# A change to a kernel

A Trainium2 kernel in Tile. Each change is traced through the code before it is run; then its result is given, and at the end why.

## The inputs

From the reference program:

~~~python
kernel_name = 'mk_sandwich_d1_jaxref_r4_0ae248'
_drawn_inputs = setup_inputs
def setup_inputs(seed: int=0):
    np.random.seed(seed)
    _w = jnp.asarray
    def _L0_attn_setup():
        import jax, jax.numpy as jnp
        import numpy as np
        B, S, D = (4, 512, 256)
        H, K = (16, 64)
        EPS = 0.001
        key = jax.random.key(seed)
        ks = jax.random.split(key, 11)
        s = 0.02
        return {'x': jax.random.normal(ks[0], (B, S, D), jnp.float32), 'Wq': jax.random.normal(ks[1], (D, H, K), jnp.float32) * s, 'bq': jnp.zeros((H, K), jnp.float32), 'Wk': jax.random.normal(ks[2], (D, H, K), jnp.float32) * s, 'bk': jnp.zeros((H, K), jnp.float32), 'Wv': jax.random.normal(ks[3], (D, H, K), jnp.float32) * s, 'bv': jnp.zeros((H, K), jnp.float32), 'Wo': jax.random.normal(ks[4], (H, K, D), jnp.float32) * s, 'bo': jnp.zeros((D,), jnp.float32), 'gamma': jnp.ones((D,), jnp.float32), 'beta': jnp.zeros((D,), jnp.float32)}
    _L0_attn_in = _L0_attn_setup()
    def _L0_ffn_setup():
        import jax, jax.numpy as jnp
        import numpy as np
        DIM = 256
        HIDDEN = 768
        SCALE = 1.0 / 127.0
        def _dequant(w_int, dtype):
            return w_int.astype(dtype) * jnp.asarray(SCALE, dtype)
        key = jax.random.key(seed)
        k_x, k_g, k_u, k_d = jax.random.split(key, 4)
        x = jax.random.normal(k_x, (4, 512, DIM), dtype=jnp.float32)
        w_gate = jax.random.randint(k_g, (HIDDEN, DIM), -127, 128, dtype=jnp.int32)
        w_up = jax.random.randint(k_u, (HIDDEN, DIM), -127, 128, dtype=jnp.int32)
        w_down = jax.random.randint(k_d, (DIM, HIDDEN), -127, 128, dtype=jnp.int32)
        return {'x': x, 'w_gate': w_gate, 'w_up': w_up, 'w_down': w_down}
    _L0_ffn_in = _L0_ffn_setup()
    _d = {'L0_attn_x': _L0_attn_in['x'], 'L0_attn_Wq': _L0_attn_in['Wq'], 'L0_attn_bq': _L0_attn_in['bq'], 'L0_attn_Wk': _L0_attn_in['Wk'], 'L0_attn_bk': _L0_attn_in['bk'], 'L0_attn_Wv': _L0_attn_in['Wv'], 'L0_attn_bv': _L0_attn_in['bv'], 'L0_attn_Wo': _L0_attn_in['Wo'], 'L0_attn_bo': _L0_attn_in['bo'], 'L0_attn_gamma': _L0_attn_in['gamma'], 'L0_attn_beta': _L0_attn_in['beta'], 'L0_ffn_w_gate': _L0_ffn_in['w_gate'], 'L0_ffn_w_up': _L0_ffn_in['w_up'], 'L0_ffn_w_down': _L0_ffn_in['w_down']}
    _x0 = _d['L0_attn_x']
    _d['L0_attn_x'] = jax.random.normal(jax.random.fold_in(jax.random.key(seed), 1), (2, 2048, 256), dtype=_x0.dtype)
    del _x0
    return _d
def setup_inputs(seed=0):
    import zlib
    import numpy as np
    out = dict(_drawn_inputs(seed))
    spreads = {'L0_attn_bq': (0.0, 0.8),
     'L0_attn_bk': (0.0, 2.0),
     'L0_attn_bv': (0.0, 0.349),
     'L0_attn_bo': (0.0, 0.1),
     'L0_attn_gamma': (1.0, 0.2),
     'L0_attn_beta': (0.0, 0.1)}
    factors = {'L0_attn_Wq': 8.0, 'L0_attn_Wk': 8.0, 'L0_attn_Wv': 8.0}
    for name, (base, spread) in spreads.items():
        noise = np.random.default_rng([zlib.crc32(name.encode()), seed]).standard_normal(out[name].shape)
        drawn = base * np.exp(spread * noise) if base else spread * noise
        out[name] = jnp.asarray(drawn.astype(out[name].dtype))
    for name, factor in factors.items():
        out[name] = (out[name] * factor).astype(out[name].dtype)
    return out
~~~

## The kernel

This version passes the check below.

~~~python
from contextlib import ExitStack
import concourse.bass as bass
import concourse.tile as tile
from concourse import mybir
from concourse.masks import make_identity
from concourse._compat import with_exitstack
F32 = mybir.dt.float32
F32R = mybir.dt.float32r
I32 = mybir.dt.int32
AF = mybir.ActivationFunctionType
ALU = mybir.AluOpType
AX = mybir.AxisListType
PSUM = bass.MemoryType.PSUM
P = 128
LN_EPS = 1e-5
ATTN_EPS = 1e-3
WSCALE = 1.0 / 127.0
@with_exitstack
def kernel_body(
    ctx: ExitStack,
    tc: tile.TileContext,
    x: bass.AP,
    Wq: bass.AP,
    bq: bass.AP,
    Wk: bass.AP,
    bk: bass.AP,
    Wv: bass.AP,
    bv: bass.AP,
    Wo: bass.AP,
    bo: bass.AP,
    gamma: bass.AP,
    beta: bass.AP,
    w_gate: bass.AP,
    w_up: bass.AP,
    w_down: bass.AP,
    out: bass.AP,
):
    nc = tc.nc
    B, S, D = x.shape
    H, K = Wq.shape[1:]
    HID = w_gate.shape[0]
    DC = D // P
    NT = S // P
    NP = H // 2
    QB = 512
    NQ = S // QB
    QT = QB // P
    HC = HID // P
    TB = 512
    TT = TB // P
    NC = S // TB
    QSCALE = float(K) ** -0.5
    assert K == 64 and DC == 2 and NT == 16 and NQ == 4 and NP % 2 == 0
    const = ctx.enter_context(tc.tile_pool(name="const", bufs=1))
    small = {}
    st = ctx.enter_context(tc.tile_pool(name="st", bufs=2))
    dram = ctx.enter_context(tc.tile_pool(name="dram", bufs=1, space=bass.MemoryType.DRAM))
    ident = const.tile([P, P], F32, name="ident")
    make_identity(nc, ident)
    ones = const.tile([P, K], F32, name="ones")
    nc.vector.memset(ones, 1.0)
    attn_dram = dram.tile([B, NC, P, TT, D], F32, name="attn_dram")
    x1_dram = dram.tile([B, NC, P, TT, D], F32, name="x1_dram")
    xT_dram = dram.tile([B, NC, P, 2, DC, TB], F32, name="xT_dram")
    wg_dram = dram.tile([P, 2, DC, HID], F32, name="wg_dram")
    wu_dram = dram.tile([P, 2, DC, HID], F32, name="wu_dram")
    wd_dram = dram.tile([P, 2, HC, D], F32, name="wd_dram")
    mvx = [const.tile([P, NT, 2], F32, name=f"mvx{b}") for b in range(B)]
    rsx = [const.tile([P, NT], F32, name=f"rsx{b}") for b in range(B)]
    nbx = [const.tile([P, NT], F32, name=f"nbx{b}") for b in range(B)]
    small["pool"] = st
    def f32(t):
        return t.bitcast(F32)
    def ln_stats(src_tiles, mv, t0):
        for i, s in enumerate(src_tiles):
            bs = small["pool"].tile([P, 6], F32, tag="bs", name="bs")
            nc.vector.bn_stats(out=bs, in_=s)
            nc.vector.bn_aggr(out=mv[:, t0 + i, :], in_=bs)
    def ln_rstd(rs, nb, mv, n, eps, eng=None, bank=None):
        eng = eng or nc.vector
        def temp(k, name, dtype=F32):
            if bank is not None and name not in ("ng", "ny"):
                return bank[:, k * n : (k + 1) * n]
            return small["pool"].tile([P, n], dtype, tag=f"{name}{n}", name=name, bufs=2)
        v = temp(0, "nv")
        eng.tensor_scalar(v, mv[:, :, 1], eps, None, ALU.add)
        g = temp(1, "ng", I32)
        eng.tensor_scalar(g, v.bitcast(I32), -0.5, 1597463007.0, ALU.mult, ALU.add)
        def stt(out, a, s, b, op0):
            if eng is nc.vector:
                eng.scalar_tensor_tensor(out, a, s, b, op0, ALU.mult)
            else:
                eng.tensor_scalar(a, a, s, None, op0)
                eng.tensor_tensor(out, a, b, ALU.mult)
        h = temp(2, "nh")
        eng.tensor_scalar(h, v, -0.5, None, ALU.mult)
        y = g.bitcast(F32)
        for i in range(3):
            t = temp(3, "nt")
            eng.tensor_tensor(t, h, y, ALU.mult)
            t2 = temp(4, "nu")
            eng.tensor_tensor(t2, t, y, ALU.mult)
            d = rs if i == 2 else temp(5, "ny")
            stt(d, t2, 1.5, y, ALU.add)
            y = d
        stt(nb, mv[:, :, 0], -1.0, rs, ALU.mult)
    def ln_apply(dst, src, rstd, nbias):
        nc.scalar.activation(dst, src, AF.Identity, bias=nbias, scale=rstd)
    def x_like(ap, b, c):
        return ap[b, c * TB : (c + 1) * TB, :].rearrange("(t p) d -> p t d", p=P)
    def x_chunk(b, c):
        return x_like(x, b, c)
    def rows(ap, n):
        return ap.unsqueeze(1).to_broadcast([P, n, D])
    aw = ctx.enter_context(tc.tile_pool(name="aw", bufs=1))
    kp = ctx.enter_context(tc.tile_pool(name="kp", bufs=6))
    op = ctx.enter_context(tc.tile_pool(name="op", bufs=1))
    sp = ctx.enter_context(tc.tile_pool(name="sp", bufs=2))
    hd = ctx.enter_context(tc.tile_pool(name="hd", bufs=1))
    banks = {}
    def bank():
        return banks["pool"].tile([P, 512], F32, tag="x", name="misc")
    def double():
        return banks["t"].tile([P, 2, 512], F32, tag="t", name="t")
    gamma_bc = aw.tile([P, D], F32, name="gamma_bc")
    nc.gpsimd.dma_start(out=gamma_bc, in_=gamma.partition_broadcast(P))
    beta_bc = aw.tile([P, D], F32, name="beta_bc")
    nc.gpsimd.dma_start(out=beta_bc, in_=beta.partition_broadcast(P))
    bo_bc = aw.tile([P, D], F32, name="bo_bc")
    nc.gpsimd.dma_start(out=bo_bc, in_=bo.partition_broadcast(P))
    bq_sb = aw.tile([P, NP], F32, name="bq_sb")
    nc.gpsimd.dma_start(out=bq_sb, in_=bq.rearrange("(g t) k -> (t k) g", t=2))
    bk_sb = aw.tile([P, NP], F32, name="bk_sb")
    nc.gpsimd.dma_start(out=bk_sb, in_=bk.rearrange("(g t) k -> (t k) g", t=2))
    xh = aw.tile([P, DC, S], F32R, tag="xh", name="xh")
    xl = aw.tile([P, DC, S], F32R, tag="xl", name="xl")
    acc = aw.tile([P, NT, D], F32, name="acc")
    wo, accs, pvs, raws, ctxs, sums, invs = ({} for _ in range(7))
    def split(dst, src):
        nc.scalar.copy(dst[:, 0], src)
        nc.vector.tensor_tensor(dst[:, 1], src, f32(dst[:, 0]), ALU.subtract)
    def half(e):
        return slice(e * K, (e + 1) * K)
    def sum_up(u, ps):
        for e in range(2):
            nc.tensor.matmul(ps[half(e), :], ones, accs[u][:, e, :], start=True, stop=True)
        accs.pop(u)
    def sum_rows(u, row):
        few = op.tile([P, 2, QT], F32, tag="few", name="few")
        for e in range(2):
            for i in range(QT):
                nc.sync.dma_start(
                    out=few[:, e, i : i + 1],
                    in_=row[e * K : e * K + 1, i * P : (i + 1) * P].rearrange(
                        "o (q n) -> o q n", n=1
                    ),
                )
        sums[u] = few
    def first_half(u, w):
        ps = pvs.pop(u)
        r = op.tile([P, 2, QB], F32, tag="rr", name="rr")
        if w is None:
            nc.scalar.copy(r[:, 0, :], ps[:, 0, :])
        else:
            nc.scalar.copy(r, ps)
            sum_rows(w, r[:, 1, :])
        raws[u] = r[:, 0, :]
    def cs_item(u):
        f = op.tile([P, QB], F32, tag="cf", name="cf")
        nc.vector.tensor_tensor(f, pvs.pop(u)[:, 0, :], raws.pop(u), ALU.add)
        t = op.tile([P, 2, QB], F32R, tag="cs", name="cs", bufs=2)
        nc.scalar.copy(t[:, 0], f)
        nc.gpsimd.tensor_tensor(t[:, 1], f, f32(t[:, 0]), ALU.subtract)
        ctxs[u] = t
    def inv_item(u):
        t = op.tile([P, 2, QT], F32, tag="rc", name="rc")
        nc.vector.reciprocal(t, sums.pop(u))
        invs[u] = t
    def wo_half(u, n):
        b, p, c = u
        t, w, inv = ctxs[u], wo[b, p], invs[u]
        both = double() if "t" in banks else None
        ps = [both[:, e, :] if both is not None else end_bank() for e in range(2)]
        for i in range(2):
            s = slice((2 * n + i) * P, (2 * n + i + 1) * P)
            for k, (ci, wi) in enumerate(((0, 0), (0, 1), (1, 0))):
                for e in range(2):
                    nc.tensor.matmul(
                        ps[e][:, i * D : (i + 1) * D],
                        t[half(e), ci, s],
                        w[half(e), wi, :],
                        start=k == 0,
                        stop=k == 2,
                    )
        for e in range(2):
            for i in range(2):
                q = 2 * n + i
                a = acc[:, TT * c + q, :]
                nc.vector.scalar_tensor_tensor(
                    a, ps[e][:, i * D : (i + 1) * D], inv[:, e, q : q + 1], a, ALU.mult, ALU.add
                )
        if n == 1:
            ctxs.pop(u), invs.pop(u)
            if p == NP - 1 and (b == 0 or c == 0):
                nc.sync.dma_start(
                    out=attn_dram[b, c], in_=acc[:, TT * c : TT * (c + 1), :]
                )
    def head_job(b, c, eng=None):
        def norm(dst, src, eps):
            mv = st.tile([P, TT, 2], F32, tag="mvh", name="mvh")
            ln_stats([src[:, i, :] for i in range(TT)], mv, 0)
            rs = st.tile([P, TT], F32, tag="rsh", name="rsh")
            nb = st.tile([P, TT], F32, tag="nbh", name="nbh")
            ln_rstd(rs, nb, mv, TT, eps, eng)
            yield "R"
            for i in range(TT):
                ln_apply(dst[:, i, :], src[:, i, :], rs[:, i : i + 1], nb[:, i : i + 1])
        def tile(tag, name):
            return hd.tile([P, TT, D], F32, tag=tag, name=name)
        x0 = tile("hx", "hx")
        nc.sync.dma_start(out=x0, in_=x_chunk(b, c))
        y = tile("hy", "hy")
        nc.sync.dma_start(out=y, in_=attn_dram[b, c])
        yield "R"
        yield from norm(y, y, ATTN_EPS)
        nc.gpsimd.tensor_tensor(y, y, rows(gamma_bc, TT), ALU.mult)
        nc.gpsimd.tensor_tensor(y, y, rows(beta_bc, TT), ALU.add)
        yield "R"
        yield from norm(y, y, LN_EPS)
        nc.gpsimd.tensor_tensor(x0, x0, y, ALU.add)
        nc.sync.dma_start(out=x1_dram[b, c], in_=x0)
        yield "R"
        yield from norm(y, x0, LN_EPS)
        yield "F"
        ps = double()
        for dc in range(DC):
            for i in range(TT):
                nc.tensor.transpose(
                    ps[:, dc, i * P : (i + 1) * P], y[:, i, dc * P : (dc + 1) * P], ident
                )
        for dc in range(DC):
            t = tile(("ht", "hy")[dc], "hn").rearrange("p (w i) d -> p w (i d)", w=2)
            t = t.bitcast(F32R)
            split(t, ps[:, dc, :])
            for w in range(2):
                nc.sync.dma_start(out=xT_dram[b, c, :, w, dc, :], in_=f32(t[:, w, :]))
    def prep_jobs():
        jobs = []
        def piece(w, dst, o, i0):
            src = hd.tile([P, TT, D], F32, tag="hx", name="wi")[:, 0, :].bitcast(I32)
            nc.sync.dma_start(out=src, in_=w[o * P : (o + 1) * P, i0 * P : (i0 + 2) * P])
            yield "R"
            f = hd.tile([P, TT, D], F32, tag="hy", name="wf")[:, 0, :]
            nc.scalar.copy(f, src)
            yield "F"
            yield "F"
            ps = double()[:, 0, :]
            for i in range(2):
                nc.tensor.transpose(ps[:, i * P : (i + 1) * P], f[:, i * P : (i + 1) * P], ident)
            t = hd.tile([P, TT, D], F32, tag="ht", name="wt")[:, :2, :].bitcast(F32R)
            split(t, ps[:, : 2 * P])
            for k in range(2):
                nc.sync.dma_start(
                    out=dst[:, k, i0 : i0 + 2, o * P : (o + 1) * P],
                    in_=f32(t[:, k, :]).rearrange("p (i n) -> p i n", i=2),
                )
        for w, dst, no, ni in (
            (w_gate, wg_dram, HC, DC),
            (w_up, wu_dram, HC, DC),
            (w_down, wd_dram, DC, HC),
        ):
            for o in range(no):
                for i0 in range(0, ni, 2):
                    jobs.append(piece(w, dst, o, i0))
        return jobs
    fwt, x0T = {}, {}
    def load_ffn(which):
        if which < 2:
            full = aw.tile([P, DC, S], F32R, tag=("xh", "xl")[which], name=f"fw{which}")
            full = full.rearrange("p c n -> p (c n)")
            n = 2 * DC * HID
            t = full[:, :n].rearrange("p (w c n) -> p w c n", w=2, c=DC)
            for w in range(2):
                for dc in range(DC):
                    nc.sync.dma_start(
                        out=f32(t[:, w, dc, :]), in_=(wg_dram, wu_dram)[which][:, w, dc, :]
                    )
                    yield None
            x0T[which] = full[:, n : n + DC * TB].rearrange("p (c n) -> p c n", c=DC)
            nc.sync.dma_start(out=f32(x0T[which]), in_=xT_dram[0, 0, :, which])
        else:
            i = 2 * (which - 2)
            t = kp.tile([P, 2, 2, D], F32R, tag="T1", name=f"fw{which}")
            for w in range(2):
                nc.sync.dma_start(out=f32(t[:, w]), in_=wd_dram[:, w, i : i + 2, :])
                yield None
        fwt[which] = t
    chunks = [(b, c) for b in range(B) for c in range(NC)]
    OWN = len(chunks) - NC
    x1s = {}
    def own_y(ch):
        c = chunks[ch][1]
        return acc[:, c * TT : (c + 1) * TT, :]
    def own_job(ch):
        b, c = chunks[ch]
        y = own_y(ch)
        def norm(dst, src, eps, *then):
            pool = small["pool"]
            mv = pool.tile([P, TT, 2], F32, tag="mvh4", name="mvh")
            for n in range(0, TT, 2):
                ln_stats([src[:, n + i, :] for i in range(2)], mv, n)
                if n == 0:
                    yield
            rs = pool.tile([P, TT], F32, tag="rsh4", name="rsh")
            nb = pool.tile([P, TT], F32, tag="nbh4", name="nbh")
            ln_rstd(rs, nb, mv, TT, eps, *chain())
            for n in range(0, TT, 2):
                yield
                for i in range(n, n + 2):
                    ln_apply(dst[:, i, :], src[:, i, :], rs[:, i : i + 1], nb[:, i : i + 1])
                for out, t, op in then:
                    eng = nc.gpsimd
                    o = out[:, n : n + 2, :]
                    eng.tensor_tensor(o, o, t[:, n : n + 2, :], op)
        k = ch - OWN
        pool, tag = ((hd, "hx"), (hd, "hy"), (kp, "T1"), (kp, "T1"))[k]
        x0 = x1s[ch] = pool.tile([P, TT, D], F32, tag=tag, name="fx")
        nc.sync.dma_start(out=x0, in_=x_chunk(b, c))
        yield from norm(
            y, y, ATTN_EPS, (y, rows(gamma_bc, TT), ALU.mult), (y, rows(beta_bc, TT), ALU.add)
        )
        yield
        yield from norm(y, y, LN_EPS, (x0, y, ALU.add))
        yield
        yield from norm(y, x0, LN_EPS)
    def chain():
        if "chain" in banks:
            return nc.vector, banks["chain"].tile([P, 512], F32, tag="c", name="chain")
        return nc.gpsimd, None
    units = [(b, p, c) for b in range(B) for p in range(NP) for c in range(NQ)]
    last = units[-1]
    EV = mybir.EngineType
    def drain(job):
        for _ in job:
            pass
    with ExitStack() as actx:
        bw = actx.enter_context(tc.tile_pool(name="bw", bufs=1))
        wp = actx.enter_context(tc.tile_pool(name="wp", bufs=1))
        qp = actx.enter_context(tc.tile_pool(name="qp", bufs=3))
        vp = actx.enter_context(tc.tile_pool(name="vp", bufs=5))
        ptp = actx.enter_context(tc.tile_pool(name="ptp", bufs=9))
        ps_t = actx.enter_context(tc.tile_pool(name="ps_t", bufs=2, space=PSUM))
        ps_x = actx.enter_context(tc.tile_pool(name="ps_x", bufs=2, space=PSUM))
        banks["t"] = ps_t
        def xdouble():
            return ps_x.tile([P, 2, 512], F32, tag="x", name="s")
        unit_f = op.tile([P, 512], F32, tag="raw", name="unit_f", bufs=2)[:, :P]
        nc.gpsimd.memset(unit_f, 0.0)
        for e in range(2):
            nc.gpsimd.memset(unit_f[e * K : e * K + 1, :], 1.0)
        unit = bw.tile([P, P], F32R, name="unit")
        nc.scalar.copy(unit, unit_f)
        n8 = bw.tile([P, QT, P], F32, name="n8")
        nc.gpsimd.memset(n8, 0.0)
        wqk, wv, KT, QN, SH, V, nm, pts = ({} for _ in range(8))
        def raw_w():
            return op.tile([P, 512], F32, tag="raw", name="raw_w", bufs=2)
        def load_w(i, b, p, raw=None):
            r = (raw or raw_w)()[:, : DC * P].rearrange("p (c n) -> p c n", c=DC)
            nc.sync.dma_start(
                out=r.rearrange("p c (h k) -> p c h k", k=K),
                in_=(Wq, Wk)[i][:, 2 * p : 2 * p + 2, :].rearrange("(c p) h k -> p c h k", p=P),
            )
            yield "R"
            t = wp.tile([P, 2, DC, P], F32R, tag="w" + "qk"[i], name="wqk")
            nc.scalar.copy(t[:, 0], r)
            nc.gpsimd.tensor_tensor(t[:, 1], r, f32(t[:, 0]), ALU.subtract)
            wqk[i, b, p] = t
        def load_wv(b, pg, raw=None):
            r = (raw or raw_w)().rearrange("p (c n) -> p c n", c=DC)
            nc.sync.dma_start(
                out=r.rearrange("p c (h k) -> p c h k", k=K),
                in_=Wv[:, 4 * pg : 4 * pg + 4, :].rearrange("(c p) h k -> p c h k", p=P),
            )
            bias = wp.tile([P, 4 * K], F32, tag="bv", name="bv_bc")
            nc.sync.dma_start(
                out=bias,
                in_=bv[4 * pg : 4 * pg + 4, :].rearrange("h k -> (h k)").partition_broadcast(P),
            )
            yield "R"
            t = wp.tile([P, 2, DC, 4 * K], F32R, tag="wv", name="wv")
            nc.scalar.copy(t[:, 0], r)
            nc.gpsimd.tensor_tensor(t[:, 1], r, f32(t[:, 0]), ALU.subtract)
            wv[b, pg] = t, bias
        def load_wo(b, p):
            r = raw_w()[:, :D]
            nc.sync.dma_start(
                out=r, in_=Wo[2 * p : 2 * p + 2].rearrange("t k d -> (t k) d")
            )
            yield "R"
            t = op.tile([P, 2, D], F32R, tag="wo", name="wo", bufs=2)
            nc.scalar.copy(t[:, 0], r)
            nc.gpsimd.tensor_tensor(t[:, 1], r, f32(t[:, 0]), ALU.subtract)
            wo[b, p] = t
        def add_bo(c):
            a = acc[:, c * TT : (c + 1) * TT, :]
            nc.gpsimd.tensor_tensor(a, a, rows(bo_bc, TT), ALU.add)
        def next_acc(b, c):
            t = hd.tile([P, TT, D], F32, tag="hx", name="xa")
            nc.sync.dma_start(out=t, in_=x_chunk(b, c))
            yield "R"
            for i in range(TT):
                k = c * TT + i
                ln_apply(
                    acc[:, k, :], t[:, i, :], rsx[b][:, k : k + 1], nbx[b][:, k : k + 1]
                )
            add_bo(c)
        def x_load(b, c):
            t = hd.tile([P, TT, D], F32, tag="ht", name="xc")
            nc.sync.dma_start(out=t, in_=x_chunk(b, c))
            return t
        def x_stats_item(b, c):
            t = x_load(b, c)
            yield "R"
            ln_stats([t[:, i, :] for i in range(TT)], mvx[b], c * TT)
            k = slice(c * TT, (c + 1) * TT)
            ln_rstd(rsx[b][:, k], nbx[b][:, k], mvx[b][:, k, :], TT, LN_EPS, nc.gpsimd)
        def x_norm(b, c, t):
            for i in range(TT):
                k = c * TT + i
                ln_apply(t[:, i, :], t[:, i, :], rsx[b][:, k : k + 1], nbx[b][:, k : k + 1])
        def x_item(c, t):
            ps = double()
            for dc in range(DC):
                for i in range(TT):
                    nc.tensor.transpose(
                        ps[:, dc, i * P : (i + 1) * P], t[:, i, dc * P : (dc + 1) * P], ident
                    )
            s = slice(c * TB, (c + 1) * TB)
            nc.scalar.copy(xh[:, :, s], ps)
            nc.vector.tensor_tensor(xl[:, :, s], ps, f32(xh[:, :, s]), ALU.subtract)
        def next_x(b, c):
            t = x_load(b, c)
            yield "R"
            x_norm(b, c, t)
            yield "F"
            x_item(c, t)
        def projs(*what):
            ps = double()
            done = []
            for k, (i, b, p, c) in enumerate(what):
                w, s = wqk[i, b, p], slice(c * TB, (c + 1) * TB)
                n = 0
                for dc in range(DC):
                    for wi, xx in ((0, xh), (0, xl), (1, xh)):
                        nc.tensor.matmul(
                            ps[:, k, :], w[:, wi, dc, :], xx[:, dc, s], start=n == 0, stop=n == 5
                        )
                        n += 1
                if i == 0:
                    t = QN[b, p, c] = qp.tile([P, 2, QB], F32R, tag="QN", name="QN")
                else:
                    t = KT[b, p, c] = kp.tile([P, 2, TB], F32R, tag="T1", name="KT")
                done.append((t, ps[:, k, :], (bq_sb, bk_sb)[i][:, p : p + 1]))
            for t, o, bias in done:
                nc.scalar.activation(t[:, 0], o, AF.Identity, bias=bias)
                nc.vector.scalar_tensor_tensor(
                    t[:, 1], o, bias, f32(t[:, 0]), ALU.add, ALU.subtract
                )
        def v_tile(b, pg, vi):
            t = V[b, pg, vi] = vp.tile([P, 4, 4 * K], F32, tag="v", name="v")
            w, bias = wv[b, pg]
            ps = double().rearrange("p a (t n) -> p (a t) n", t=2)
            for j in range(4):
                s = slice((4 * vi + j) * P, (4 * vi + j + 1) * P)
                n = 0
                for dc in range(DC):
                    for xx, wi in ((xh, 0), (xh, 1), (xl, 0)):
                        nc.tensor.matmul(
                            ps[:, j, :], xx[:, dc, s], w[:, wi, dc, :],
                            start=n == 0, stop=n == 5,
                        )
                        n += 1
            nc.vector.tensor_tensor(
                t, ps, bias.unsqueeze(1).to_broadcast([P, 4, 4 * K]), ALU.add
            )
        def max_pair(u, i):
            b, p, c = u
            if i == 0:
                nm[u] = sp.tile([P, 2, QT, 4], F32, tag="nm", name="nm")
            kc, qt = i // QT, i % QT
            s = xdouble()
            for e in range(2):
                nc.tensor.matmul(
                    s[:, e, :],
                    QN[u][half(e), 0, qt * P : (qt + 1) * P],
                    KT[b, p, kc][half(e), 0, :],
                    start=True,
                    stop=True,
                )
            nc.vector.tensor_reduce(nm[u][:, :, qt, kc : kc + 1], s, AX.X, ALU.max, negate=True)
        def shift_min(u):
            nc.vector.tensor_reduce(
                n8[:, :, 0 : K + 1 : K].rearrange("p q e -> p e q"), nm.pop(u), AX.X, ALU.min
            )
        def shift_row(u):
            ps = double()[:, 0, :]
            for qt in range(QT):
                nc.tensor.transpose(ps[:, qt * P : (qt + 1) * P], n8[:, qt, :], ident)
            SH[u] = bw.tile([P, QB], F32R, tag="sh", name="sh", bufs=2)
            nc.scalar.copy(SH[u], ps)
        def scores(u, kt):
            b, p, c = u
            pt = pts[u, kt] = ptp.tile([P, 2, QB], F32, tag="pt", name="pt")
            k, q, sh = KT[b, p, kt // 4], QN[u], SH[u]
            s = slice((kt % 4) * P, (kt % 4 + 1) * P)
            ps = double()
            for n in range(4):
                for e in range(2):
                    h = half(e)
                    w, r = (
                        (k[h, 0, s], q[h, 0, :]),
                        (k[h, 0, s], q[h, 1, :]),
                        (k[h, 1, s], q[h, 0, :]),
                        (unit[h, :], sh[h, :]),
                    )[n]
                    nc.tensor.matmul(ps[:, e, :], w, r, start=n == 0, stop=n == 3)
            nc.scalar.activation(pt, ps, AF.Exp, scale=QSCALE)
        def add_up(u, j):
            p8 = [pts[u, 8 * j + i] for i in range(8)]
            n = 4 if u == last else 6
            two = sp.tile([P, 2, QB], F32, tag="two", name="two", bufs=1)
            nc.vector.tensor_tensor(two, p8[n], p8[n + 1], ALU.add)
            for t in p8[n + 2 :]:
                nc.vector.tensor_tensor(two, two, t, ALU.add)
            todo = p8[:n] + [two]
            if j == 0:
                accs[u] = sp.tile([P, 2, QB], F32, tag="acc", name="accs")
                nc.gpsimd.tensor_tensor(accs[u], todo[0], todo[1], ALU.add)
                todo = todo[2:]
            for t in todo:
                nc.gpsimd.tensor_tensor(accs[u], accs[u], t, ALU.add)
        def pv(u, kt):
            b, p, c = u
            if kt % 8 == 0:
                pvs[u] = xdouble()
            pt = pts.pop((u, kt))
            v = V[b, p // 2, kt // 4]
            for e in range(2):
                n = (p % 2) * 2 * K + e * K
                nc.tensor.matmul(
                    pvs[u][half(e), 0, :],
                    v[:, kt % 4, n : n + K],
                    pt[:, e, :],
                    start=kt % 8 == 0,
                    stop=kt % 8 == 7,
                )
        prep = prep_jobs()
        def items(g):
            b, p, c = units[g]
            at = {}
            def put(j, kind, f, *a, late=False):
                at.setdefault((j, kind), []).append((late, lambda: f(*a)))
            def now(j, f, *a):
                def job():
                    f(*a)
                    yield from ()
                put(j, "F", job)
            left = len(units) - g
            if b and p == 0:
                put(0, "R", next_acc, b, c)
            if b == 0 and p and prep:
                put(0, "R", lambda: prep.pop(0), late=True)
            if b == 1 and 4 * p + c in (5, 11, 17, 23):
                put(0, "R", head_job, 0, (5, 11, 17, 23).index(4 * p + c), nc.gpsimd, late=True)
            if left == 3:
                put(1, "R", load_ffn, 0)
            if left == 2:
                put(0, "R", load_ffn, 1)
                put(1, "R", load_ffn, 2)
            if left == 1:
                put(0, "R", load_ffn, 3)
            if left == 2:
                put(1, "R", lambda: ahead_job, late=True)
            if b == 0 and p == 0:
                put(0, "R", x_stats_item, 1, c, late=True)
            want = [(0, *units[g + 2])] if left > 2 else []
            nb, npair = (b, p + 1) if p + 1 < NP else (b + 1, 0)
            if nb < B:
                same = nb == b
                want += [
                    (1, nb, npair, i)
                    for i in {1: (0,) if same else (), 2: (1,) if same else (0, 1), 3: (2, 3)}.get(c, ())
                ]
            for i in range(0, len(want), 2):
                now(0, projs, *want[i : i + 2])
            if c == 0 and p % 2 == 0:
                if g == 0:
                    now(0, v_tile, 0, 0, 2)
                now(0, v_tile, b, p // 2, 3)
            if nb == B:
                return at
            if c == 0:
                put(0, "R", load_w, 1, nb, npair)
            if c == 1:
                put(0, "R", load_w, 0, nb, npair)
            if c == 2:
                put(0, "R", load_wo, nb, npair)
            if nb != b and c < 2:
                put(0, "R", next_x, nb, 2 * c)
                put(1, "R", next_x, nb, 2 * c + 1)
            if npair % 2 == 0:
                pg = npair // 2
                if c == 0:
                    put(1, "R", load_wv, nb, pg)
                if c == 2:
                    now(1, v_tile, nb, pg, 0)
                if c == 3:
                    now(1, v_tile, nb, pg, 1)
                    now(1, v_tile, nb, pg, 2)
            return at
        def begin():
            first = units[0]
            xs = [acc[:, c * TT : (c + 1) * TT, :] for c in range(NC)]
            def raw(tag):
                return lambda: hd.tile([P, TT, D], F32, tag=tag, name="raw").rearrange(
                    "p t d -> p (t d)"
                )[:, :512]
            ws = [load_w(0, 0, 0), load_w(1, 0, 0, raw("hx")), load_wv(0, 0, raw("hy"))]
            for c in range(NC):
                nc.sync.dma_start(out=xs[c], in_=x_chunk(0, c))
                if c < 3:
                    next(ws[c])
            def stats(c):
                ln_stats([xs[c][:, i, :] for i in range(TT)], mvx[0], c * TT)
            def rstd(c, n):
                k = slice(c * TT, (c + n) * TT)
                ln_rstd(rsx[0][:, k], nbx[0][:, k], mvx[0][:, k, :], n * TT, LN_EPS)
            def maxima(a, b, u=first):
                for i in range(a, b):
                    max_pair(u, i)
            stats(0)
            rstd(0, 1)
            for w in ws[:2]:
                drain(w)
            x_norm(0, 0, xs[0])
            stats(1)
            x_item(0, xs[0])
            stats(2)
            projs((0, *first), (1, 0, 0, 0))
            stats(3)
            rstd(1, 3)
            x_norm(0, 1, xs[1])
            maxima(0, 2)
            x_item(1, xs[1])
            maxima(2, 4)
            projs((1, 0, 0, 1))
            x_norm(0, 2, xs[2])
            maxima(4, 6)
            x_item(2, xs[2])
            maxima(6, 8)
            projs((1, 0, 0, 2))
            x_norm(0, 3, xs[3])
            drain(ws[2])
            maxima(8, 10)
            x_item(3, xs[3])
            maxima(10, 12)
            projs((1, 0, 0, 3), (0, *units[1]))
            maxima(12, 16)
            shift_min(first)
            for i in range(2):
                v_tile(0, 0, i)
            shift_row(first)
            drain(load_wo(0, 0))
            for c in range(NC):
                add_bo(c)
        ahead_job = own_job(OWN)
        running = []
        def advance(kind, new):
            todo = running + [(kind, late, f()) for late, f in new]
            running.clear()
            for n, late, j in sorted(todo, key=lambda x: x[1]):
                go = n in (kind, None)
                if go:
                    n = next(j, "end")
                if n != "end":
                    running.append((n, late, j))
        def run_unit(g, u):
            at = items(g)
            ahead = units[g + 1] if g + 1 < len(units) else None
            behind = units[g - 1] if g else None
            for j in range(2):
                for i in range(8):
                    if ahead and (j or i < 7):
                        max_pair(ahead, 8 * j + i)
                    scores(u, 8 * j + i)
                if ahead and not j:
                    max_pair(ahead, 7)
                if j == 1:
                    if ahead:
                        shift_min(ahead)
                    if behind:
                        inv_item(behind)
                if j == 1 and behind:
                    wo_half(behind, 0)
                if j == 0 and g > 1:
                    wo_half(units[g - 2], 1)
                add_up(u, j)
                advance("R", at.get((j, "R"), []))
                if j == 0:
                    advance("F", at.get((j, "F"), []))
                for i in range(8):
                    pv(u, 8 * j + i)
                if j == 0:
                    if behind:
                        sum_up(behind, pvs[u][:, 1, :])
                    first_half(u, behind)
                else:
                    if ahead:
                        shift_row(ahead)
                    cs_item(u)
                    advance("F", at.get((j, "F"), []))
        with tc.manual_schedule(engines={EV.PE, EV.DVE, EV.Activation, EV.Pool}):
            begin()
            for g, u in enumerate(units):
                run_unit(g, u)
            for _, _, j in running:
                if j is not ahead_job:
                    drain(j)
    banks.pop("t")
    banks["pool"] = ctx.enter_context(tc.tile_pool(name="ps_m", bufs=1, space=PSUM))
    banks["chain"] = ctx.enter_context(tc.tile_pool(name="ps_c", bufs=1, space=PSUM))
    fs = ctx.enter_context(tc.tile_pool(name="fs", bufs=2))
    small["pool"] = ctx.enter_context(tc.tile_pool(name="fst", bufs=2))
    fh = ctx.enter_context(tc.tile_pool(name="fh", bufs=11))
    ps_g = ctx.enter_context(tc.tile_pool(name="ps_g", bufs=2, space=PSUM))
    ps_f = ctx.enter_context(tc.tile_pool(name="ps_f", bufs=2, space=PSUM))
    xTs, hTs, fps = {}, {}, {}
    def x_tile(ch):
        t = fs.tile([P, 2, DC, TB], F32R, tag="xT", name="xT")
        xTs[ch] = [t[:, 0], t[:, 1]]
        return t
    def ffn_load(ch):
        if ch >= OWN:
            return
        b, c = chunks[ch]
        if ch:
            nc.sync.dma_start(out=f32(x_tile(ch)), in_=xT_dram[b, c])
        else:
            xTs[0] = [x0T[0], x0T[1]]
        t = fs.tile([P, TT, D], F32, tag="x1", name="x1")
        nc.sync.dma_start(out=t, in_=x1_dram[b, c])
        x1s[ch] = t
    def x_out(ch):
        y = own_y(ch)
        t = x_tile(ch)
        for dc in range(DC):
            ps = bank()
            for i in range(TT):
                nc.tensor.transpose(
                    ps[:, i * P : (i + 1) * P], y[:, i, dc * P : (dc + 1) * P], ident
                )
            split(t[:, :, dc, :], ps)
            yield
    def gate_up(ch, hc):
        gp = ps_g.tile([P, TB], F32, tag="g", name="gp")
        up = ps_g.tile([P, TB], F32, tag="u", name="up")
        for ps, w in ((gp, fwt[0]), (up, fwt[1])):
            n = 0
            for dc in range(DC):
                for wi, xi in ((0, 0), (0, 1), (1, 0)):
                    nc.tensor.matmul(
                        ps,
                        w[:, wi, dc, hc * P : (hc + 1) * P],
                        xTs[ch][xi][:, dc, :],
                        start=n == 0,
                        stop=n == 5,
                    )
                    n += 1
        sg = fs.tile([P, TB], F32, tag="sg", name="sg")
        nc.scalar.activation(sg, gp, AF.Silu, scale=WSCALE)
        hf = fs.tile([P, TB], F32, tag="hf", name="hf")
        nc.vector.scalar_tensor_tensor(hf, up, WSCALE * WSCALE, sg, ALU.mult, ALU.mult)
        t = fh.tile([P, 2, TB], F32R, tag="hT", name="hT")
        nc.scalar.copy(t[:, 0], hf)
        nc.gpsimd.tensor_tensor(t[:, 1], hf, f32(t[:, 0]), ALU.subtract)
        hTs[ch, hc] = t
    def down(ch, i, hcs=range(HC)):
        if hcs[0] == 0 and ch == end:
            pool, tag = ((ps_g, "g"), (ps_g, "u"), (ps_f, "f"), (ps_f, "f"))[i]
            fps[ch, i] = pool.tile([P, TB], F32, tag=tag, name="fp")
        elif hcs[0] == 0 and i % 2 == 0:
            fps[ch, i // 2] = ps_f.tile([P, 2, D], F32, tag="f", name="fp")
        for hc in hcs:
            for n, (hi, wi) in enumerate(((0, 0), (0, 1), (1, 0))):
                nc.tensor.matmul(
                    fp_tile(ch, i),
                    hTs[ch, hc][:, hi, i * P : (i + 1) * P],
                    fwt[2 + hc // 2][:, wi, hc % 2, :],
                    start=hc == 0 and n == 0,
                    stop=hc == HC - 1 and n == 2,
                )
    def fp_tile(ch, i):
        if ch == end:
            return fps[ch, i][:, :D]
        return fps[ch, i // 2][:, i % 2, :]
    def end_stats(ch, i, mv):
        ln_stats([fp_tile(ch, i)], mv, i)
    def end_rstd(mv):
        rs = small["pool"].tile([P, TT], F32, tag="rso", name="rso")
        nb = small["pool"].tile([P, TT], F32, tag="nbo", name="nbo")
        ln_rstd(rs, nb, mv, TT, LN_EPS, *chain())
        return rs, nb
    def end_mv():
        return small["pool"].tile([P, TT, 2], F32, tag="mvo", name="mvo")
    def end_out(ch, i, rs, nb, eng):
        b, c = chunks[ch]
        o = fs.tile([P, 2, D], F32, tag="o", name="o")
        for k in range(2):
            s = slice(i + k, i + k + 1)
            ln_apply(o[:, k, :], fp_tile(ch, i + k), rs[:, s], nb[:, s])
        eng.tensor_tensor(o, o, x1s[ch][:, i : i + 2, :], ALU.add)
        nc.sync.dma_start(out=x_like(out, b, c)[:, i : i + 2, :], in_=o)
    def end_job(ch):
        mv = end_mv()
        for i in range(TT + 1):
            if i < TT:
                down(ch, i)
            if i:
                end_stats(ch, i - 1, mv)
            if i == TT:
                ready = end_rstd(mv)
            yield
        end_out(ch, 0, *ready, nc.gpsimd)
        yield
        end_out(ch, 2, *ready, nc.gpsimd)
    def finish(ch):
        mv = end_mv()
        for i in range(TT):
            down(ch, i, range(HC - 1))
        for i in range(TT):
            down(ch, i, range(HC - 1, HC))
            end_stats(ch, i, mv)
        ready = end_rstd(mv)
        for i in range(0, TT, 2):
            end_out(ch, i, *ready, nc.vector)
    def last_units():
        wo_half(units[-2], 1)
        yield
        ps = bank()
        sum_up(last, ps)
        row = op.tile([P, 2, QB], F32, tag="rr", name="rr")[:, 0, :]
        nc.scalar.copy(row, ps)
        sum_rows(last, row)
        yield
        yield
        inv_item(last)
        yield
        wo_half(last, 0)
        yield
        wo_half(last, 1)
    def end_bank():
        return ps_f.tile([P, TB], F32, tag="f", name="fp")
    drain(load_ffn(4))
    slots, jobs = [], [ahead_job]
    end = len(chunks) - 1
    OWN_AT = {1: OWN + 1, 12: OWN + 2, 24: OWN + 3}
    with tc.manual_schedule(engines={EV.PE, EV.DVE, EV.Activation, EV.Pool}):
        ffn_load(0)
        ffn_load(1)
        for ch in range(len(chunks)):
            for hc in range(HC):
                gate_up(ch, hc)
                n = len(slots)
                if n == 0:
                    jobs.append(last_units())
                if n in OWN_AT:
                    jobs.append(own_job(OWN_AT[n]))
                if ch > 0 and hc == 1:
                    jobs.insert(0, end_job(ch - 1))
                if hc == 3 and OWN <= ch + 1 < len(chunks):
                    jobs.append(x_out(ch + 1))
                for j in list(jobs):
                    if next(j, j) is j:
                        jobs.remove(j)
                if hc == 2 and 0 < ch < end:
                    ffn_load(ch + 1)
                slots.append((ch, hc))
        for j in jobs:
            drain(j)
        finish(end)
_INS = [
    "L0_attn_x",
    "L0_attn_Wq",
    "L0_attn_bq",
    "L0_attn_Wk",
    "L0_attn_bk",
    "L0_attn_Wv",
    "L0_attn_bv",
    "L0_attn_Wo",
    "L0_attn_bo",
    "L0_attn_gamma",
    "L0_attn_beta",
    "L0_ffn_w_gate",
    "L0_ffn_w_up",
    "L0_ffn_w_down",
]
_OUTS = [((2, 2048, 256), "float32")]
def kernel(**inputs):
    import numpy as _np
    import concourse.bacc as _bacc
    import concourse.tile as _tile
    from concourse import mybir as _mybir
    from concourse.bass_utils import run_bass_kernel_spmd as _run
    nc = _bacc.Bacc("TRN2", target_bir_lowering=False, num_devices=1)
    arrays, args = {}, []
    for name in _INS:
        a = _np.ascontiguousarray(inputs[name])
        arrays[f"in_{name}_dram"] = a
        args.append(
            nc.dram_tensor(
                f"in_{name}_dram", a.shape, _mybir.dt.from_np(a.dtype), kind="ExternalInput"
            ).ap()
        )
    for i, (shape, dtype) in enumerate(_OUTS):
        dt = _mybir.dt.from_np(_np.dtype(dtype))
        args.append(nc.dram_tensor(f"out_{i}_dram", shape, dt, kind="ExternalOutput").ap())
    with _tile.TileContext(nc, schedule_with_timeline_sim=True) as tc:
        kernel_body(tc, *args)
    r = _run(nc, [arrays], core_ids=[0])
    got = tuple(r.results[0][f"out_{i}_dram"] for i in range(len(_OUTS)))
    return got[0]
~~~

## The check

Each version is built for the chip and then run in the instruction-level simulator with its race detector on. The run must end, and the outputs must be finite and agree with the reference within bounds. A version can fail by a data race, a semaphore race, a deadlock, NaN or inf, wrong values, a read of memory that it has not written, or a refusal by the build. The simulator fills memory that was never written with NaN and refuses most reads of bytes that still belong to an earlier tile. Tile gives a tile its slot at its first write; tiles of one tag take their slots in the order in which the code first writes them, while other ready work may be reordered; a deadlock over slots is found when the kernel is built.

## Change 1, to the kernel above

~~~diff
--- before.py
+++ after.py
@@ -126,12 +126,12 @@
     nc.gpsimd.dma_start(out=gamma_bc, in_=gamma.partition_broadcast(P))
     beta_bc = aw.tile([P, D], F32, name="beta_bc")
     nc.gpsimd.dma_start(out=beta_bc, in_=beta.partition_broadcast(P))
-    bo_bc = aw.tile([P, D], F32, name="bo_bc")
-    nc.gpsimd.dma_start(out=bo_bc, in_=bo.partition_broadcast(P))
     bq_sb = aw.tile([P, NP], F32, name="bq_sb")
     nc.gpsimd.dma_start(out=bq_sb, in_=bq.rearrange("(g t) k -> (t k) g", t=2))
     bk_sb = aw.tile([P, NP], F32, name="bk_sb")
     nc.gpsimd.dma_start(out=bk_sb, in_=bk.rearrange("(g t) k -> (t k) g", t=2))
+    bo_bc = aw.tile([P, D], F32, name="bo_bc")
+    nc.gpsimd.dma_start(out=bo_bc, in_=bo.partition_broadcast(P))
     xh = aw.tile([P, DC, S], F32R, tag="xh", name="xh")
     xl = aw.tile([P, DC, S], F32R, tag="xl", name="xl")
     acc = aw.tile([P, NT, D], F32, name="acc")
@@ -226,9 +226,11 @@
         nc.gpsimd.tensor_tensor(y, y, rows(gamma_bc, TT), ALU.mult)
         nc.gpsimd.tensor_tensor(y, y, rows(beta_bc, TT), ALU.add)
         yield "R"
+        yield "R"
         yield from norm(y, y, LN_EPS)
         nc.gpsimd.tensor_tensor(x0, x0, y, ALU.add)
         nc.sync.dma_start(out=x1_dram[b, c], in_=x0)
+        yield "R"
         yield "R"
         yield from norm(y, x0, LN_EPS)
         yield "F"
@@ -354,7 +356,7 @@
         banks["t"] = ps_t
         def xdouble():
             return ps_x.tile([P, 2, 512], F32, tag="x", name="s")
-        unit_f = op.tile([P, 512], F32, tag="raw", name="unit_f", bufs=2)[:, :P]
+        unit_f = op.tile([P, 2, QB], F32, tag="rr", name="unit_f")[:, 0, :P]
         nc.gpsimd.memset(unit_f, 0.0)
         for e in range(2):
             nc.gpsimd.memset(unit_f[e * K : e * K + 1, :], 1.0)
@@ -402,19 +404,19 @@
             nc.scalar.copy(t[:, 0], r)
             nc.gpsimd.tensor_tensor(t[:, 1], r, f32(t[:, 0]), ALU.subtract)
             wo[b, p] = t
-        def add_bo(c):
+        def next_acc(b, c):
+            if b:
+                t = hd.tile([P, TT, D], F32, tag="hx", name="xa")
+                nc.sync.dma_start(out=t, in_=x_chunk(b, c))
+                yield "R"
+                for i in range(TT):
+                    k = c * TT + i
+                    ln_apply(
+                        acc[:, k, :], t[:, i, :], rsx[b][:, k : k + 1], nbx[b][:, k : k + 1]
+                    )
             a = acc[:, c * TT : (c + 1) * TT, :]
             nc.gpsimd.tensor_tensor(a, a, rows(bo_bc, TT), ALU.add)
-        def next_acc(b, c):
-            t = hd.tile([P, TT, D], F32, tag="hx", name="xa")
-            nc.sync.dma_start(out=t, in_=x_chunk(b, c))
-            yield "R"
-            for i in range(TT):
-                k = c * TT + i
-                ln_apply(
-                    acc[:, k, :], t[:, i, :], rsx[b][:, k : k + 1], nbx[b][:, k : k + 1]
-                )
-            add_bo(c)
+            yield from ()
         def x_load(b, c):
             t = hd.tile([P, TT, D], F32, tag="ht", name="xc")
             nc.sync.dma_start(out=t, in_=x_chunk(b, c))
@@ -467,7 +469,7 @@
                 nc.vector.scalar_tensor_tensor(
                     t[:, 1], o, bias, f32(t[:, 0]), ALU.add, ALU.subtract
                 )
-        def v_tile(b, pg, vi):
+        def v_tile(b, pg, vi, early=False):
             t = V[b, pg, vi] = vp.tile([P, 4, 4 * K], F32, tag="v", name="v")
             w, bias = wv[b, pg]
             ps = double().rearrange("p a (t n) -> p (a t) n", t=2)
@@ -481,9 +483,12 @@
                             start=n == 0, stop=n == 5,
                         )
                         n += 1
-            nc.vector.tensor_tensor(
-                t, ps, bias.unsqueeze(1).to_broadcast([P, 4, 4 * K]), ALU.add
-            )
+            bias = bias.unsqueeze(1).to_broadcast([P, 4, 4 * K])
+            if early:
+                nc.scalar.copy(t, ps)
+                nc.gpsimd.tensor_tensor(t, t, bias, ALU.add)
+            else:
+                nc.vector.tensor_tensor(t, ps, bias, ALU.add)
         def max_pair(u, i):
             b, p, c = u
             if i == 0:
@@ -567,9 +572,9 @@
                     yield from ()
                 put(j, "F", job)
             left = len(units) - g
-            if b and p == 0:
+            if p == 0:
                 put(0, "R", next_acc, b, c)
-            if b == 0 and p and prep:
+            if b == 0 and p and c != 2 and prep:
                 put(0, "R", lambda: prep.pop(0), late=True)
             if b == 1 and 4 * p + c in (5, 11, 17, 23):
                 put(0, "R", head_job, 0, (5, 11, 17, 23).index(4 * p + c), nc.gpsimd, late=True)
@@ -581,7 +586,7 @@
             if left == 1:
                 put(0, "R", load_ffn, 3)
             if left == 2:
-                put(1, "R", lambda: ahead_job, late=True)
+                put(1, "R", ahead, late=True)
             if b == 0 and p == 0:
                 put(0, "R", x_stats_item, 1, c, late=True)
             want = [(0, *units[g + 2])] if left > 2 else []
@@ -595,9 +600,8 @@
             for i in range(0, len(want), 2):
                 now(0, projs, *want[i : i + 2])
             if c == 0 and p % 2 == 0:
-                if g == 0:
-                    now(0, v_tile, 0, 0, 2)
-                now(0, v_tile, b, p // 2, 3)
+                if g:
+                    now(0, v_tile, b, p // 2, 3)
             if nb == B:
                 return at
             if c == 0:
@@ -633,48 +637,58 @@
                     next(ws[c])
             def stats(c):
                 ln_stats([xs[c][:, i, :] for i in range(TT)], mvx[0], c * TT)
-            def rstd(c, n):
+            def rstd(c, n, eng=None):
                 k = slice(c * TT, (c + n) * TT)
-                ln_rstd(rsx[0][:, k], nbx[0][:, k], mvx[0][:, k, :], n * TT, LN_EPS)
-            def maxima(a, b, u=first):
+                ln_rstd(rsx[0][:, k], nbx[0][:, k], mvx[0][:, k, :], n * TT, LN_EPS, eng)
+            def maxima(a, b):
                 for i in range(a, b):
-                    max_pair(u, i)
+                    max_pair(first, i)
             stats(0)
             rstd(0, 1)
-            for w in ws[:2]:
-                drain(w)
+            drain(ws[0])
             x_norm(0, 0, xs[0])
+            drain(ws[1])
             stats(1)
+            rstd(1, 1, nc.gpsimd)
+            stats(2)
             x_item(0, xs[0])
-            stats(2)
-            projs((0, *first), (1, 0, 0, 0))
+            x_norm(0, 1, xs[1])
             stats(3)
-            rstd(1, 3)
-            x_norm(0, 1, xs[1])
+            rstd(2, 2, nc.gpsimd)
+            projs((0, *first))
+            projs((1, 0, 0, 0))
             maxima(0, 2)
             x_item(1, xs[1])
-            maxima(2, 4)
+            maxima(2, 3)
+            x_norm(0, 2, xs[2])
             projs((1, 0, 0, 1))
-            x_norm(0, 2, xs[2])
-            maxima(4, 6)
+            maxima(3, 5)
             x_item(2, xs[2])
+            drain(ws[2])
+            x_norm(0, 3, xs[3])
+            maxima(5, 6)
+            projs((1, 0, 0, 2))
             maxima(6, 8)
-            projs((1, 0, 0, 2))
-            x_norm(0, 3, xs[3])
-            drain(ws[2])
-            maxima(8, 10)
             x_item(3, xs[3])
+            maxima(8, 9)
+            projs((1, 0, 0, 3))
+            maxima(9, 10)
+            v_tile(0, 0, 0, True)
             maxima(10, 12)
-            projs((1, 0, 0, 3), (0, *units[1]))
-            maxima(12, 16)
+            projs((0, *units[1]))
+            maxima(12, 13)
+            v_tile(0, 0, 1, True)
+            maxima(13, 15)
+            v_tile(0, 0, 2, True)
+            maxima(15, 16)
             shift_min(first)
-            for i in range(2):
-                v_tile(0, 0, i)
+            v_tile(0, 0, 3, True)
             shift_row(first)
             drain(load_wo(0, 0))
-            for c in range(NC):
-                add_bo(c)
         ahead_job = own_job(OWN)
+        def ahead():
+            for _ in ahead_job:
+                yield "R"
         running = []
         def advance(kind, new):
             todo = running + [(kind, late, f()) for late, f in new]
@@ -691,11 +705,11 @@
             behind = units[g - 1] if g else None
             for j in range(2):
                 for i in range(8):
-                    if ahead and (j or i < 7):
+                    if ahead and i < 7:
                         max_pair(ahead, 8 * j + i)
                     scores(u, 8 * j + i)
-                if ahead and not j:
-                    max_pair(ahead, 7)
+                if ahead:
+                    max_pair(ahead, 8 * j + 7)
                 if j == 1:
                     if ahead:
                         shift_min(ahead)
@@ -724,8 +738,8 @@
             begin()
             for g, u in enumerate(units):
                 run_unit(g, u)
-            for _, _, j in running:
-                if j is not ahead_job:
+            for n, late, j in running:
+                if not late:
                     drain(j)
     banks.pop("t")
     banks["pool"] = ctx.enter_context(tc.tile_pool(name="ps_m", bufs=1, space=PSUM))
@@ -822,13 +836,14 @@
         eng.tensor_tensor(o, o, x1s[ch][:, i : i + 2, :], ALU.add)
         nc.sync.dma_start(out=x_like(out, b, c)[:, i : i + 2, :], in_=o)
     def end_job(ch):
-        mv = end_mv()
-        for i in range(TT + 1):
-            if i < TT:
+        mv, before = end_mv(), ()
+        for tiles in ((0,), (1,), (2, 3), ()):
+            for i in tiles:
                 down(ch, i)
-            if i:
-                end_stats(ch, i - 1, mv)
-            if i == TT:
+            for i in before:
+                end_stats(ch, i, mv)
+            before = tiles
+            if not tiles:
                 ready = end_rstd(mv)
             yield
         end_out(ch, 0, *ready, nc.gpsimd)
@@ -852,8 +867,8 @@
         row = op.tile([P, 2, QB], F32, tag="rr", name="rr")[:, 0, :]
         nc.scalar.copy(row, ps)
         sum_rows(last, row)
-        yield
-        yield
+        for _ in range(3):
+            yield
         inv_item(last)
         yield
         wo_half(last, 0)
@@ -864,7 +879,7 @@
     drain(load_ffn(4))
     slots, jobs = [], [ahead_job]
     end = len(chunks) - 1
-    OWN_AT = {1: OWN + 1, 12: OWN + 2, 24: OWN + 3}
+    OWN_AT = {2: OWN + 1, 14: OWN + 2, 24: OWN + 3}
     with tc.manual_schedule(engines={EV.PE, EV.DVE, EV.Activation, EV.Pool}):
         ffn_load(0)
         ffn_load(1)
~~~

### Trace

1. Hunks in diff order.
 - `bo_bc` and its DMA move below `bk_sb` (pool `aw`).
 - `head_job` gains two `yield "R"` (tags `hx`, `hy`, `ht` of `hd`, one slot each).
 - `unit_f` moves from tag `raw` to tag `rr` of `op`.
 - `add_bo` is folded into `next_acc`, which now also runs for b=0.
 - `v_tile` gets an `early` path: ScalarE copy from PSUM, then a Pool add in SBUF.
 - `prep` pieces are not started at c=2.
 - `ahead_job` is wrapped by `ahead`.
 - `v_tile` with vi 2 and 3 of group 0 moves to `begin`, which is reordered, with `rstd` partly on Pool.
 - `max_pair(ahead, 15)` moves behind the scores of kt 15.
 - The final drain takes only jobs that are not late.
 - `end_job`, `last_units` and `OWN_AT` get new timings.

2. `bo_bc`: written by its DMA before any reader, and its first reader is `next_acc` at g=0. Nothing else uses that tile's bytes. Closed.

3. `head_job` length. It starts at unit 32+5, j=0. Its yields are now R, R, R, R, R, R, R, R, F, nine in all. The start gives the first, and eight more R calls give the F at unit 32+9, j=0. The F call of that same half ends it. The next one starts at 32+11. The last starts at 32+23 and ends at 32+27, while `own_job(OWN)` takes `hx` at g=62. No overlap on `hx`, `hy` or `ht`.

4. `unit_f` in `rr`: `op.tile([P, 2, QB], ..., tag="rr")` has the shape of `first_half`'s `r`, so the slot does not grow. Memset and `nc.scalar.copy(unit, unit_f)` both come before `begin`, ahead of the first `r`. Both rows that `unit` needs are written, and the rest is zeroed. Closed by that copy.

5. `next_acc` for b=0: at g=c it adds `bo` to chunk c of `acc`, which `x_norm` filled in place and `x_item` read in `begin`. The first accumulation into chunk 0 is `wo_half(units[0], 0)` at g=1, j=1, after g=0's add. Chunk 3 is added at g=3, and its `wo_half` comes at g=4. A generator with `yield from ()` ends in the first `next`. Closed.

6. `v_tile` early: the `ps` view is [P, 4, 256] over two banks; ScalarE may read PSUM in fp32, and the Pool add has only SBUF operands. `bias` and `wv` come from `drain(ws[2])`, placed before `v_tile(0, 0, 0, True)`. All `x_item` calls precede as well. `vp` has five slots and four are filled. Fine.

7. `begin` maxima: index i needs `KT` i//4. i=4 lies in `maxima(3, 5)`, after `projs((1, 0, 0, 1))`; i=8 after `projs((1, 0, 0, 2))`; i=12 after `projs((1, 0, 0, 3))`. `rstd(1, 1, nc.gpsimd)` precedes `x_norm(0, 1, ...)`, and `rstd(2, 2, ...)` precedes both later norms. Order holds.

8. `prep` pieces, counted. HC=6 and DC=2: gate gives 6 pieces, up 6, down 2*3=6, total 18. The old condition started four per p: p=1..4 took 16, p=5 the last two, at g=20 and g=21. The new one starts three per p (c=0, 1, 3): p=1..6 takes exactly 18. All get run, and the last starts at p=6, c=3, which is g=27.

9. When does that last piece end? At g=27, j=0, R: DMA into `hx`, yields R. At j=1, R: the copy into `hy`, yields F. At j=1, F: only the second `yield "F"`. At g=28, j=0, R: its kind is F, so it stays. At g=28, j=0, F: transposes, then `t = hd.tile(..., tag="ht", name="wt")` and `split(t, ...)`, whose first write is `nc.scalar.copy(dst[:, 0], src)`.

10. Does anything else hold `ht` at g=28? There b=0, p=7, c=0, so (nb, npair) is (1, 0), and `if nb != b and c < 2` puts `next_x` for chunk 0 at j=0, R. `x_load` takes `tag="ht"` as `xc` and loads it by DMA. The call `advance("R", ...)` precedes `advance("F", ...)` in that half, so `xc` is first written before `wt` in the code. `hd` has `bufs=1`: one slot.

11. What releases `xc`? `next_x` stops at `yield "R"` and resumes at g=28, j=1, R, with `x_norm` (ScalarE, in place); at j=1, F, `x_item` transposes it. All this follows the `wt` copy in the code. The copy sits on Activation, one of the engines of `tc.manual_schedule`, and so do the `ln_apply` instructions of `x_norm`. The copy needs the slot that `xc` holds; `xc` is not freed until `ln_apply`, queued behind the copy, and the transposes have run. A cycle.

12. Could `wt` take the slot first? Tiles of one tag are first written in code order, so `xc` precedes it. Could the sort by `late` reverse the order? It orders jobs within one call only, and these are two calls. The former finish at g=22 lay far from g=28. The cycle stands.

13. Remaining places. `ahead` yields R per step, is late, and is left undrained; the FFN part resumes `ahead_job` itself. `max_pair(ahead, 15)` still precedes `shift_min(ahead)`.

 `last_units` takes seven steps, n=0..6, and `end_job(0)` enters at n=7, so the `f` tag does not interleave. `end_job` evacuates tiles 0 and 1 before `end_rstd`, and it has one `f` slot per pair. `own_job(OWN + 1)` starts at n=2, well before its `x_out` at n=27; the others start at 14 and 24, before 33 and 39.

14. Weighing: the one fault found is the slot cycle on `ht` at g=28. It does not depend on timing and would be met while the kernel is built. The forecast is a deadlock.

Verdict before the run: it deadlocks (chance of passing: 4 in 100).

### Result

The version deadlocked.

~~~text
DeadlockException: Deadlock detected!
Tile fw0_25883 (needed by I-25884, InstDMACopy from kernel.py::287) is waiting for a slot of tag 'xh' of pool 'aw' (bufs=1); all of that tag's slots are held by xh_107.
Tile fw1_26064 (needed by I-26065, InstDMACopy from kernel.py::287) is waiting for a slot of tag 'xl' of pool 'aw' (bufs=1); all of that tag's slots are held by xl_108.
Tile bv_bc_15436 (needed by I-15437, InstDMACopy from kernel.py::388) is waiting for a slot of tag 'bv' of pool 'wp' (bufs=1); all of that tag's slots are held by bv_bc_12204.
Tile raw_w_12400 (needed by I-12401, InstDMACopy from kernel.py::372) is waiting for a slot of tag 'raw' of pool 'op' (bufs=2); all of that tag's slots are held by raw_w_11992, raw_w_12202.
Tile xa_14077 (needed by I-14078, InstDMACopy from kernel.py::410) is waiting for a slot of tag 'hx' of pool 'hd' (bufs=1); all of that tag's slots are held by xa_13672.
Tile wt_12009 (needed by I-12010, InstTensorCopy from kernel.py::140) is waiting for a slot of tag 'ht' of pool 'hd' (bufs=1); all of that tag's slots are held by xc_11994.
Tile s_12059 (needed by I-12060, InstMatmult from kernel.py::499) is waiting for a slot of tag 'x' of pool 'ps_x' (bufs=2); all of that tag's slots are held by s_12014, s_12044.
If the tiles on a line above must be live at the same time, raise bufs= for their tag or give some of them another tag.
  line 943, in kernel: with _tile.TileContext(nc, schedule_with_timeline_sim=True) as tc:
~~~

## Trying a fix

Steps 9 to 11 found it: `wt_12009` waits for the one `ht` slot, held by `xc_11994`, and the `split` copy precedes the reads that free it. The eighteenth `prep` piece must start before g=27; p=6, c=2 does that and keeps the other skips.

~~~diff
--- before.py
+++ after.py
@@ -575,5 +575,5 @@
             if p == 0:
                 put(0, "R", next_acc, b, c)
-            if b == 0 and p and c != 2 and prep:
+            if b == 0 and p and (c != 2 or p == 6) and prep:
                 put(0, "R", lambda: prep.pop(0), late=True)
             if b == 1 and 4 * p + c in (5, 11, 17, 23):
~~~

Starts for p=1 to 5 take fifteen pieces, and p=6 takes three at g=24, 25 and 26. The last piece writes `wt` at g=27, j=0, F, before `xc` at g=28. Back-to-back starts already occur at c=0 and c=1, so `hx` and `hy` gain no new overlap. No tile grows. The remaining risk is a fault in the reordered `begin` or the later phases that the deadlock hid; the other slot counts seem to hold. Chance of passing: 88 in 100.

The patched version passed the check.

The patched version passed, which confirms that starting the eighteenth `prep` piece at g=26 removes the deadlock; it was not run on a chip. It cures the fault by moving the piece's writes ahead of `xc` in the code order, and gives up the c=2 skip at p=6. "must start before g=27" is too strong: a tag of its own for `wt` would also part the two tiles, if another tile gave up the SBUF for it, and was not tried.

## Why change 1 failed

What decides the case is the check's statement on slots, that tiles of one tag are first written in code order, together with the order that `tc.manual_schedule` keeps on Activation: a copy cannot wait for a slot that only later work on its own queue frees. Before the change, four starts per `p` kept the two tiles apart: the last piece started at g=21 and ended at g=22, six units before `next_x` loads into `ht`.

On a chip. The build stops while the instructions are being ordered, so no program exists and nothing reaches a chip.

The trace in hindsight. The forecast was right, by the right cause: steps 8 to 11 hold, and the message names the pair they found. Step 13 is false where it says "`end_job` evacuates tiles 0 and 1 before `end_rstd`"; there `end_stats` only reads the tiles, and `end_out`, after `end_rstd`, evacuates all four. Its remark of one `f` slot per pair is right, and two slots serve two pairs. That detail does not touch the verdict. The failing run settles nothing about the places the trace closed; the patched version, which keeps them, passes the check.

To carry over. When a change thins out how often staggered jobs are started, recount when the last one finishes and compare it with the next users of each tag it writes, counting that tag's slots, in the code order of the engines under `tc.manual_schedule`.
